# A change to a kernel

A Trainium2 kernel in raw Bass. Each change is traced through the code before it is run; then its result is given, and at the end why.

## The inputs

From the reference program:

~~~python
kernel_name = 'mk_seq_postln_d2_jaxref_r8_a6da7d'
~~~

The reference program's inputs, by name, type and shape:

~~~text
L0_attn_x: float32 [8, 512, 128]
L0_attn_w_qkv: float32 [384, 128]
L0_attn_w_fc: float32 [128, 128]
L0_attn_b_fc: float32 [128]
L0_attn_gamma: float32 [128]
L0_attn_beta: float32 [128]
L0_ffn_ln1_scale: float32 [128]
L0_ffn_ln1_shift: float32 [128]
L0_ffn_wq: float32 [128, 128]
L0_ffn_wk: float32 [128, 128]
L0_ffn_wv: float32 [128, 128]
L0_ffn_wo: float32 [128, 128]
L0_ffn_bo: float32 [128]
L0_ffn_ln2_scale: float32 [128]
L0_ffn_ln2_shift: float32 [128]
L0_ffn_gate_w: float32 [128, 8]
L0_ffn_w1: float32 [8, 128, 256]
L0_ffn_w2: float32 [8, 128, 256]
L0_ffn_w3: float32 [8, 256, 128]
L1_attn_Wq: float32 [128, 128]
L1_attn_Wk: float32 [128, 128]
L1_attn_Wv: float32 [128, 128]
L1_attn_Wr: float32 [128, 128]
L1_attn_u_bias: float32 [16, 8]
L1_attn_v_bias: float32 [16, 8]
L1_ffn_U1: float32 [128, 32]
L1_ffn_V1: float32 [32, 512]
L1_ffn_b1: float32 [512]
L1_ffn_U2: float32 [512, 32]
L1_ffn_V2: float32 [32, 128]
L1_ffn_b2: float32 [128]
~~~

## The kernel

This version passes the check below. Parts that the changes do not touch are left out, as marked.

~~~python
from contextlib import ExitStack
import concourse.bass as bass
from concourse import mybir
F32 = mybir.dt.float32
BF16 = mybir.dt.bfloat16
U32 = mybir.dt.uint32
F32R = mybir.dt.float32r
ACT = mybir.ActivationFunctionType
ALU = mybir.AluOpType
AX_X = mybir.AxisListType.X
P = 128
NB = 8
L = 512
NT = L // P
H = 16
DH = 8
G = 4
NG = H // G
NI = NB * NG
VW = DH + 1
# ... lines 21 to 26 stand in the diff
RANK = 32
EPS = 1e-5
HW = 16
BIG = -1e30
Q = 32
TG = G * NT
W = L + Q
HT = TG // 2
CW = HT * W + P - Q
class Chain:
    def __init__(self, eng, sem, n, per):
        self.eng, self.sem, self.n, self.per, self.k = eng, sem, n, per, 0
    def step(self, ins):
        self.k += 1
        ins.then_inc(self.sem, 1)
        self.eng.wait_ge(self.sem, self.n * self.per + self.k)
    def done(self):
        assert self.k == self.per, (self.k, self.per)
class Semaphores:
    def __init__(self, nc, earlier=None):
        self.nc, self.all = nc, []
        self.earlier = earlier
    def new(self, name):
        self.all.append(self.nc.alloc_semaphore(name))
        return self.all[-1]
    def block(self, ctx):
        if self.earlier is not None:
            self.nc.clear_and_free_semaphores(self.earlier.all)
        return ctx.enter_context(self.nc.Block())
    def finish(self):
        self.nc.clear_and_free_semaphores(self.all)
        self.nc.all_engine_barrier()
def row_on_all(v, width=P):
    return bass.AP(tensor=v.tensor, offset=v.offset, ap=[[0, P], [1, width]])
class Norm:
    def __init__(self, ctx, nc, sems, name):
        self.stats = ctx.enter_context(nc.sbuf_tensor(name + "_stats", [P, NT, 6], F32))
        self.mv = ctx.enter_context(nc.sbuf_tensor(name + "_mv", [P, NT, 2], F32))
        self.rstd = ctx.enter_context(nc.sbuf_tensor(name + "_rstd", [P, NT], F32))
        self.var_eps = ctx.enter_context(nc.sbuf_tensor(name + "_var_eps", [P, NT], F32))
        self.consts = ctx.enter_context(nc.sbuf_tensor(name + "_consts", [P, 2, NT], F32))
        self.consts_set = sems.new(name + "_consts_set")
# ... lines 69 to 73 left out
    def moments(self, dve, x, count):
# ... lines 75 to 77 left out
        dve.wait_ge(self.stats_ready, count)
# ... lines 79 to 82 left out
    def root(self, pool, count):
        pool.wait_ge(self.var_ready, count)
        pool.tensor_tensor(self.var_eps[:, :], self.mv[:, :, 1], self.consts[:, 0, :], ALU.add)\
            .then_inc(self.eps_added, 1)
        pool.wait_ge(self.eps_added, count)
# ... lines 88 to 93 left out
    def apply(self, dve, out, x, count):
        dve.wait_ge(self.rstd_ready, count)
# ... lines 96 to 99 left out
def phase_attention(nc, sems, x_in, w_qkvT, w_fcT, b_fc, gamma, beta, ident_in, x1_out, z1_out):
    SCALE = P ** -0.5
    with ExitStack() as ctx:
        def sb(name, shape, dt=F32):
            return ctx.enter_context(nc.sbuf_tensor("a_" + name, shape, dt))
# ... lines 105 to 108 left out
        ident = sb("ident", [P, P])
# ... lines 110 to 165 left out
        def _(sp):
            sp.dma_start(wqkv[:, :, :], w_qkvT.rearrange("d (c e) -> d c e", c=3)).then_inc(consts, 16)
            sp.dma_start(wfc[:, :], w_fcT).then_inc(consts, 16)
            sp.dma_start(ident[:, :], ident_in).then_inc(consts, 16)
# ... lines 170 to 214 left out
        def _(pe):
            def front(n, s, loads):
                pe.wait_ge(x_in_s[s], 16 * loads)
                for t in range(NT):
                    last = pe.transpose(ps[0][:, t * P:(t + 1) * P], x[:, s, t, :], ident[:, :])
# ... lines 220 to 315 left out
def phase_project(nc, sems, z_in, scale, shift, w_in, biases, tables, ident_in, stacks_out, v9_out, name,
                  positions=None):
    NC = len(w_in) - 1
    with ExitStack() as ctx:
        def sb(nm, shape, dt=F32):
            return ctx.enter_context(nc.sbuf_tensor(f"{name}_{nm}", shape, dt))
        def sem(nm):
            return sems.new(f"{name}_{nm}")
        w = sb("w", [P, NC + 1, P])
        sc = sb("scale", [P, 2])
        bias = sb("bias", [P, NC])
        ident = sb("ident", [P, P])
        z = sb("z", [P, 2, NT, P])
        zT = sb("zT", [P, L])
        part1 = sb("part1", [P, 2, NC, L], BF16)
        part2 = sb("part2", [P, 2, NC, L], BF16)
        part3 = sb("part3", [P, 2, NC, L], BF16)
        rest1 = sb("rest1", [P, NC, L])
        v9 = sb("v9", [P, 2, NT, H * VW])
        ps_zT = ctx.enter_context(nc.psum_tensor(f"{name}_ps_zT", [P, L], F32))
        ps_c = [ctx.enter_context(nc.psum_tensor(f"{name}_ps_c{c}", [P, L], F32)) for c in range(NC)]
        ps_v = ctx.enter_context(nc.psum_tensor(f"{name}_ps_v", [P, NT * P], F32))
        if positions is not None:
            w_rT, r_in, r_stack = positions
            wr = sb("wr", [P, P])
            r = sb("r", [P, 2, L])
            r_part = [sb(f"r_part{i}", [P, 2, L], BF16) for i in range(3)]
            r_rest = sb("r_rest", [P, 2, L])
            ps_r = ctx.enter_context(nc.psum_tensor(f"{name}_ps_r", [P, 2, L], F32))
            r_loaded = sem("r_loaded")
            r_ps = sem("r_ps")
            r_split = sem("r_split")
            r_stored = sem("r_stored")
        consts = sem("consts")
        z_loaded = [sem("z_loaded0"), sem("z_loaded1")]
        zT_ps = sem("zT_ps")
        zT_sb = sem("zT_sb")
        c_ps = sem("operands_ps")
        v_ps = sem("v_ps")
        v_sb = sem("v_sb")
        ones_set = sem("ones_set")
        part1_ready = sem("part1_ready")
        rest1_ready = sem("rest1_ready")
        part2_ready = sem("part2_ready")
        part3_ready = sem("part3_ready")
        stored = [sem("stored0"), sem("stored1")]
        pool_stored = sem("pool_stored")
        pool_slots = sem("pool_slots")
        v_stored = [sem("v_stored0"), sem("v_stored1")]
# ... lines 365 to 372 stand in the diff
            for t, which in enumerate(tables[c]):
                dst = stacks_out[c][n, DH * t:DH * t + DH, :, :].rearrange("d h n -> h d n")
                eng.dma_start(dst, parts[which][:, s, c, :]).then_inc(signal, 16)
        @block.sync
        def _(sp):
            for c in range(NC + 1):
                sp.dma_start(w[:, c, :], w_in[c]).then_inc(consts, 16)
            sp.dma_start(ident[:, :], ident_in).then_inc(consts, 16)
            if scale is not None:
                sp.dma_start(sc[:, 0:1], scale.rearrange("(d o) -> d o", o=1)).then_inc(consts, 16)
                sp.dma_start(sc[:, 1:2], shift.rearrange("(d o) -> d o", o=1)).then_inc(consts, 16)
            for c in range(NC):
                if biases[c] is not None:
                    sp.dma_start(bias[:, c:c + 1], biases[c].rearrange("(d o) -> d o", o=1)).then_inc(consts, 16)
            for s in range(2):
                sp.dma_start(z[:, s, :, :], z_in[s]).then_inc(z_loaded[s], 16)
                sp.sem_inc(stored[s], STORES)
                sp.sem_inc(v_stored[s], 16)
            if positions is not None:
                sp.dma_start(wr[:, :], w_rT).then_inc(r_loaded, 16)
                sp.dma_start(r[:, :, :].rearrange("p a t -> p (a t)"), r_in).then_inc(r_loaded, 16)
            with sp.Fori(0, NB // 2) as it:
                for s in range(2):
                    n = 2 * it + s
                    sp.wait_ge(zT_ps, n + 1)
                    sp.dma_start(z[:, s, :, :], z_in[(n + 2) % NB]).then_inc(z_loaded[s], 16)
                    sp.wait_ge(v_sb, n + 1)
                    sp.dma_start(v9_out[n], v9[:, s, :, :]).then_inc(v_stored[s], 16)
                    for c in range(NSP):
                        sp.wait_ge(part3_ready, NC * (n + 1) + c + 1)
                        term_stores(sp, n, s, c, stored[s])
            for s in range(2):
                sp.wait_ge(stored[s], STORES * (NB // 2 + 1))
                sp.wait_ge(v_stored[s], 16 * (NB // 2 + 1))
                sp.wait_ge(z_loaded[s], 16 * (NB // 2 + 1))
        @block.gpsimd
        def _(pool):
            for c in range(NC):
                if biases[c] is None:
                    pool.memset(bias[:, c:c + 1], 0.0).then_inc(ones_set, 1)
            pool.memset(v9[:, :, :, :], 1.0).then_inc(ones_set, 1)
            pool.sem_inc(pool_slots, 2)
            if positions is not None:
                pool.wait_ge(r_split, 5)
                for t, which in enumerate(TERMS_K):
                    pool.dma_start(r_stack[DH * t:DH * t + DH, :, :].rearrange("d h n -> h d n"),
                                   r_part[which][:, :, :].rearrange("p a t -> p (a t)")).then_inc(r_stored, 16)
            with pool.Fori(0, NB // 2) as it:
                for s in range(2):
# ... lines 422 to 424 left out
                    pool.wait_ge(pool_stored, POOL_STORES * (n + 1))
                    pool.sem_inc(pool_slots, 1)
            if positions is not None:
                pool.wait_ge(r_stored, 16 * len(TERMS_K))
        @block.tensor
        def _(pe):
            pe.wait_ge(consts, n_const)
            if positions is not None:
# ... lines 433 to 436 left out
            with pe.Fori(0, NB // 2) as it:
                for s in range(2):
                    n = 2 * it + s
                    pe.wait_ge(z_loaded[s], 16 * it + 16)
                    for t in range(NT):
                        last = pe.transpose(ps_zT[:, t * P:(t + 1) * P], z[:, s, t, :], ident[:, :])
# ... lines 443 to 452 left out
        def _(act):
            act.wait_ge(consts, n_const)
            act.wait_ge(ones_set, n_set)
            with act.Fori(0, NB // 2) as it:
                for s in range(2):
# ... lines 458 to 464 left out
                    act.wait_ge(stored[s], STORES * (it + 1))
# ... lines 466 to 472 left out
                    act.activation(v9[:, s, :, :].rearrange("p t (h v) -> p (t h) v", v=VW)[:, :, 0:DH],
                                   ps_v[:, :].rearrange("p (g d) -> p g d", d=DH), ACT.Copy).then_inc(v_sb, 1)
# ... lines 475 to 478 left out
        def _(dve):
            dve.sem_inc(rest1_ready, NC)
            dve.sem_inc(part3_ready, NC)
            if positions is not None:
# ... lines 483 to 509 left out
def phase_causal(nc, sems, qk_stacks, v9_in, mask_in, ident_in, ctx_out):
    SCALE = DH ** -0.5
    ROWS = 64
    KEYS = ((0,), (1, 3), (2,))
    OFF = {0: 0, 1: 512, 3: 896, 2: 1024}
# ... lines 515 to 518 left out
    SLOTS = 8
    AHEAD = 3
    FIRST = 5
    ROUNDS = NI // SLOTS
# ... lines 523 to 528 left out
    STORES = 16 * 2 * NT
    with ExitStack() as ctx:
        def sb(name, shape, dt=F32):
            return ctx.enter_context(nc.sbuf_tensor("c_" + name, shape, dt))
# ... lines 533 to 537 left out
        v9 = sb("v9", [P, SLOTS, NT, G * VW])
        halves32 = sb("halves32", [P, 4, P])
        halves = sb("halves", [P, 4, P], BF16)
        ident = sb("ident", [P, P])
        zeros = sb("zeros", [P, 512], BF16)
        mx_on = sb("mx_on", [P, 2, G * NT])
        mx_off = sb("mx_off", [P, 2, G * NT])
        mx = sb("mx", [P, 2, G * NT])
        mrow = sb("mrow", [G * NT, 2, 2, P], BF16)
# ... lines 547 to 554 left out
        loaded = [sem(f"loaded{i}") for i in range(SLOTS)]
# ... lines 556 to 571 left out
        def load(eng, n, s):
            b, g = n // NG, n % NG
            for e in range(2):
                eng.dma_start(qk[ROWS * e:ROWS * e + SK, s, :, :, :].rearrange("r c p t -> r c (p t)"),
                              qk_stacks.rearrange("c b r (g e p) t -> b g e r c (p t)", g=NG, e=2)[b, g, e])\
                    .then_inc(loaded[s], 16)
            eng.dma_start(v9[:, s, :, :], v9_in.rearrange("b p t (g v) -> b g p t v", g=NG)[b, g])\
                .then_inc(loaded[s], 16)
        def load_maxima(eng, s):
            for e in range(2):
                for r in range(2):
                    at = ROWS * e + SK + r
                    eng.dma_start(qk[at:at + 1, s, 0, :, :], mrow[2 * NT * e:2 * NT * e + 2 * NT, s % 2, r, :])\
# ... lines 585 to 592 left out
        def _(sp):
            def step(it, s, left):
# ... lines 595 to 599 left out
                for b in range(NT):
                    for e in range(2):
                        at = 32 * (NT - 1 - b if e else b)
                        sp.dma_start(ctx_out.rearrange("n (e p) r i -> n e r p i", e=2)[n, e][:, :, b * P:(b + 1) * P],
                                     osb[at:at + VW, s % 2, :, e, :])\
                            .then_inc(stored[s % 2], 16)
            for c, src in enumerate((ident_in, mask_in)):
                for half in range(2):
                    for e in range(2):
                        sp.dma_start(halves32[ROWS * e:ROWS * e + ROWS, 2 * c + half, :],
                                     src[ROWS * half:ROWS * half + ROWS, :]).then_inc(consts, 16)
            sp.dma_start(ident[:, :], ident_in).then_inc(consts, 16)
            for s in range(2):
                sp.sem_inc(stored[s], 2 * STORES)
# ... lines 614 to 617 left out
            for s in range(SLOTS):
                sp.wait_ge(loaded[s], LOADS * ROUNDS)
                sp.wait_ge(m_loaded[s], 64 * ROUNDS)
            for s in range(2):
                sp.wait_ge(stored[s], STORES * (NI // 2 + 2))
        @block.tensor
        def _(pe):
            def row_tiles(n, s, p, t, turned=False):
# ... lines 626 to 630 left out
                for i, (b, lo, hi) in enumerate(ROW_FILLS[t]):
                    width = (hi - lo) * P
                    for e in range(2):
                        at = slice(ROWS * e, ROWS * e + SK)
                        last = pe.matmul(ps[:, e, to:to + width], qk[at, s, 0, p, b * P:(b + 1) * P],
                                         qk[at, s, 1, p, lo * P:hi * P], start=(t > 0 or i == 0), stop=(t > 0),
                                         skip_group_check=True)
                    to += width
                if t == 0:
                    for one, what, lo in ((one_low, mask_low, 0), (one_high, mask_high, ROWS)):
                        for e in range(2):
                            at = slice(ROWS * e, ROWS * e + ROWS)
                            last = pe.matmul(ps[:, e, :].rearrange("i (b j) -> i b j", b=NT)[:, :, lo:P],
                                             halves[at, one, :],
                                             halves[at, what, lo:P].unsqueeze(1).broadcast_to([ROWS, NT, P - lo]),
                                             start=False, stop=(one == one_high), skip_group_check=True)
# ... lines 647 to 649 left out
            def turn_maxima(n, s):
                pe.wait_ge(max_ready, n + 1)
                return pe.transpose(ps_rows[1][0:G * NT, 0, AT:AT + P], mx[:, s % 2, :], ident[:, :])
            def key_tiles(n, s, p, f):
                e, c = FILLS[f]
                ps = ps_keys[f % BANKS]
                at = slice(ROWS * e, ROWS * e + SK + 2)
                pe.wait_ge(exp_done, NF * (2 * n + p) + f + 1)
                to = 0
                for j in KEYS[c]:
                    last = pe.matmul(ps[:, to:to + WIDTH[j]], qk[at, s, 1, p, j * P:(j + 1) * P],
                                     qk[at, s, 0, p, j * P:L],
# ... lines 662 to 664 left out
            def sums(n, s, p):
                for r in range(NT + 1):
                    for i in range(NT):
                        e, b, j = (0, i, r) if r <= i else (1, NT - 1 - i, r - i - 1)
                        h, at = 2 * e + p, 2 * p + e
                        last = pe.matmul(ps_out[32 * i:32 * i + VW, at * P:(at + 1) * P],
                                         v9[:, s, j, h * VW:(h + 1) * VW],
# ... lines 672 to 674 left out
            def step(it, s, left):
                n = SLOTS * it + s
                s1, s2, s3, s4 = ((s + i) % SLOTS for i in (1, 2, AHEAD, AHEAD + 1))
                for p in range(2):
# ... lines 679 to 692 left out
                    else:
                        nxt = (n + 1, s1, 0)
                        if left >= AHEAD + 1:
                            pe.wait_ge(loaded[s4], LOADS * (it + (s + AHEAD + 1) // SLOTS + 1))
# ... lines 697 to 706 left out
                    sums(n, s, p)
# ... lines 708 to 710 left out
            for n in range(AHEAD):
                pe.wait_ge(loaded[n], LOADS)
# ... lines 713 to 715 left out
            pe.wait_ge(loaded[AHEAD], LOADS)
# ... lines 717 to 722 left out
        def _(act):
            def exponentials(n, p, f):
                e, c = FILLS[f]
                width = sum(WIDTH[j] for j in KEYS[c])
                at = OFF[KEYS[c][0]]
                act.wait_ge(keys_ps, NF * (2 * n + p) + f + 1)
                act.activation(probs[:, p, e, at:at + width], ps_keys[f % BANKS][:, 0:width], ACT.Exp, scale=SCALE)\
                    .then_inc(exp_done, 1)
            def take(n, s, uses):
                act.wait_ge(pair_done, 2 * n + 4)
                act.wait_ge(stored[s % 2], STORES * (uses + 2))
# ... lines 734 to 745 left out
            take(NI - 1, SLOTS - 1, NI // 2 - 1)
# ... lines 747 to 769 left out
        def _(dve):
            def maxima(n, s, p, t, turned=False):
# ... lines 772 to 777 left out
                else:
                    at = 0
                    for b, lo, hi in ROW_FILLS[t]:
                        width = (hi - lo) * P
                        last = dve.tensor_reduce(off[:, :, NT * p + b], ps[:, :, at:at + width], AX_X, ALU.max)
                        at += width
# ... lines 784 to 790 left out
            def split_maxima(n, s):
                turned = ps_rows[1][0:G * NT, 0, AT:AT + P]
# ... lines 793 to 829 left out
def phase_merge(nc, sems, ctx_in, x_in, w_in, b_in, ident_in, base_out, z_out, name):
    with ExitStack() as ctx:
        def sb(nm, shape, dt=F32):
            return ctx.enter_context(nc.sbuf_tensor(f"{name}_{nm}", shape, dt))
# ... lines 834 to 838 left out
        ident = sb("ident", [P, P])
        heads = sb("heads", [P, P, DH])
# ... lines 841 to 874 left out
        def _(sp):
            sp.dma_start(den[:, :], ctx_in.rearrange("n h r t -> (n h) r t")[:, DH, :]).then_inc(den_loaded, 16)
            for n in range(NB):
                sums = ctx_in.rearrange("(b g) h r t -> b g h r t", g=NG)[n].rearrange("g h r t -> (g h) r t")
                sp.dma_start(num[:, n, :], sums[:, 0:DH, :]).then_inc(num_loaded[n], 16)
# ... lines 880 to 887 left out
        def _(act):
            act.dma_start(ident[:, :], ident_in).then_inc(ident_loaded, 16)
# ... lines 890 to 930 left out
        def _(pe):
            def invert(n):
                if n >= SETS:
                    pe.wait_ge(cT_ready, n - SETS + 1)
                pe.matmul(ps_inv[n % SETS][:, :], heads[:, H * n:H * (n + 1), :].rearrange("p h d -> p (h d)"),
# ... lines 936 to 952 left out
        def _(dve):
# ... lines 954 to 958 left out
            dve.tensor_copy(heads[:, :, :], ident[:, :].unsqueeze(2).broadcast_to([P, P, DH])).then_inc(heads_set, 1)
# ... lines 960 to 962 left out
            for n in range(NB):
# ... lines 964 to 970 left out
                src = xb if b_in is not None else x
                dve.tensor_tensor(xa[:, n, :, :], ps[n % SETS][:, :].rearrange("p (t d) -> p t d", t=NT),
                                  src[:, n, :, :], ALU.add).then_inc(xa_ready, 1)
# ... lines 974 to 981 left out
def phase_experts(nc, sems, z_in, base_in, scale, shift, gate_in, w1_in, w2_in, w3_in, iota_in, ident_in,
                  weights_out, x_out):
    with ExitStack() as ctx:
        def sb(name, shape, dt=F32):
            return ctx.enter_context(nc.sbuf_tensor("e_" + name, shape, dt))
# ... lines 987 to 996 left out
        ident = sb("ident", [P, P])
# ... lines 998 to 1067 left out
        def _(sp):
# ... lines 1069 to 1096 left out
            sp.dma_start(ident[:, :], ident_in).then_inc(consts, 16)
# ... lines 1098 to 1133 left out
        def _(pe):
            HALVES = ((0, 0), (0, 1), (1, 0))
            def route(n, s, load_count):
                pe.wait_ge(z_loaded[s], load_count)
                for t in range(NT):
                    last = pe.transpose(ps_t[:, t * P:(t + 1) * P], z[:, s, t, :], ident[:, :])
# ... lines 1140 to 1145 left out
            def turn_weights(n):
                pe.wait_ge(weight_ready, n + 1)
                for t in range(NT):
                    last = pe.transpose(ps_s[0:NE, t * P:(t + 1) * P], weight[:, t, :], ident[:, :])
                last.then_inc(rows_ps, 1)
            def turn_sums(n):
                pe.wait_ge(yT_sb, n + 1)
                for t in range(NT):
                    last = pe.transpose(ps_t[:, t * P:(t + 1) * P], yT[:, t * P:(t + 1) * P], ident[:, :])
                last.then_inc(y_ps, 1)
            def up(w, ps, e, s, ready):
                for k in range(KH):
                    for i, (a, b) in enumerate(HALVES):
# ... lines 1159 to 1238 left out
        def _(dve):
# ... lines 1240 to 1320 left out
            for i, (w, halves) in enumerate(((w1, w1_halves), (w2, w2_halves))):
# ... lines 1322 to 1331 left out
def phase_last(nc, sems, x_in, u1T_in, v1_in, b1_in, u2_in, v2_in, b2_in, ident_in, out):
    KF = FF // P
    assert KF * RANK == P
    with ExitStack() as ctx:
        def sb(name, shape, dt=F32):
            return ctx.enter_context(nc.sbuf_tensor("f_" + name, shape, dt))
# ... lines 1338 to 1346 left out
        ident = sb("ident", [P, P])
# ... lines 1348 to 1360 left out
        loaded = [sem("loaded0"), sem("loaded1")]
# ... lines 1362 to 1383 left out
        def _(sp):
            for s in range(2):
                sp.dma_start(x[:, s, :, :], x_in[s]).then_inc(loaded[s], 16)
            sp.dma_start(ident[:, :], ident_in).then_inc(consts, 16)
# ... lines 1388 to 1396 left out
            def load(n, s):
                sp.wait_ge(xb_ready, n - 1)
                sp.dma_start(x[:, s, :, :], x_in[n]).then_inc(loaded[s], 16)
# ... lines 1400 to 1429 left out
        def _(pe):
            def turn(n, s, loads):
                pe.wait_ge(loaded[s], 16 * loads)
                for t in range(NT):
                    last = pe.transpose(ps_xT[:, t * P:(t + 1) * P], x[:, s, t, :], ident[:, :])
# ... lines 1435 to 1465 left out
            pe.wait_ge(uv_sb, 1)
            hidden(0, 0)
            reduced(0)
            steps(step, pe)
        @block.scalar
        def _(act):
            def gelus(n):
                for k in range(KF):
                    act.wait_ge(h_ps, KF * n + k + 1)
                    act.activation(hT[:, k, :], ps_h[k][:, :], ACT.Gelu_apprx_tanh, bias=b1[:, k:k + 1])\
                        .then_inc(h_sb, 1)
            act.wait_ge(consts, N_CONST)
            gelus(0)
            with act.Fori(1, NB) as n:
                gelus(n)
        @block.vector
        def _(dve):
            def turned(n, s):
                dve.wait_ge(xT_ps, n + 1)
                dve.tensor_copy(xT[:, s, :], ps_xT[:, :]).then_inc(xT_sb, 1)
            def copy_reduced(n):
                dve.wait_ge(q_ps, n + 1)
                dve.tensor_copy(qT[:, :], ps_q[:, :]).then_inc(q_sb, 1)
            def step(it, s, left):
                n = 2 * it + s
                if left >= 2:
                    turned(n + 2, s)
                dve.wait_ge(y_ps, n + 1)
                dve.wait_ge(xb_ready, n + 1)
                dve.tensor_tensor(t1[:, s, :, :], ps_y[:, :].rearrange("p (t d) -> p t d", t=NT),
                                  xb[:, n, :, :], ALU.add).then_inc(y_read, 1)
                if left >= 1:
                    copy_reduced(n + 1)
                dve.wait_ge(y_read, n + 2)
                norm.moments(dve, t1[:, s, :, :], n + 1)
                dve.wait_ge(stored[s], 16 * (it + 1))
                norm.apply(dve, y[:, s, :, :], t1[:, s, :, :], n + 1).then_inc(out_ready, 1)
            dve.sem_inc(y_read, 1)
            turned(0, 0)
            turned(1, 1)
            dve.wait_ge(uv_ps, 1)
# ... lines 1507 to 1513 stand in the diff
    BANKS = 3
    STEP = 4
    ROWS = 64
    LOWEST = -3.0e38
    assert NBK == HT + 1 and NBK % BANKS == 0 and STEP == NG
    with ExitStack() as ctx:
        def sb(name, shape, dt=F32):
            return ctx.enter_context(nc.sbuf_tensor("r_" + name, shape, dt))
        def sem(name):
            return sems.new("r_" + name)
        def bank(name):
# ... lines 1525 to 1531 stand in the diff
        wide = sb("wide", [P, 2, 2, CW])
        shifted = sb("shifted", [P, 2, TG, L])
        mx = sb("mx", [P, TG])
        probs = sb("probs", [P, 2, NT, L])
        osb = sb("osb", [P, G, P])
        ps_wide = [bank(f"ps_wide{i}") for i in range(BANKS)]
        ps_ac = [bank("ps_ac0"), bank("ps_ac1")]
        ps_keys = [bank("ps_keys0"), bank("ps_keys1")]
        ps_out = bank("ps_out")
        consts = sem("consts")
        pad_set = sem("pad_set")
        loaded = [sem("loaded0"), sem("loaded1")]
        qv_loaded = [sem("qv_loaded0"), sem("qv_loaded1")]
        r_loaded = sem("r_loaded")
        wide_ps = sem("wide_ps")
        wide_sb = sem("wide_sb")
        sent = [[sem(f"sent{s}{c}") for c in range(2)] for s in range(2)]
        skewed = [[sem(f"skewed{s}{c}") for c in range(2)] for s in range(2)]
        ac_ps = sem("ac_ps")
        ac_used = sem("ac_used")
        marks = sem("marks")
        bank_marks = sem("bank_marks")
        s_ready = sem("scores_ready")
        keys_ps = sem("keys_ps")
        exp_done = sem("exp_done")
        head_done = sem("head_done")
        out_sb = sem("out_sb")
        stored = sem("stored")
        block = sems.block(ctx)
        def steps(step, eng):
            for j in range(STEP):
                step(0, j, j == 0, 4)
            with eng.Fori(1, NB - 1) as it:
                for j in range(STEP):
                    step(it, j, False, 4)
            for j in range(STEP):
                step(NB - 1, j, False, STEP - 1 - j)
        def uses(it, j):
# ... lines 1570 to 1585 stand in the diff
                sp.dma_start(shifted[:, j % 2, HT * c:HT * (c + 1), :],
                             bass.AP(tensor=src.tensor, offset=src.offset + P - 1, ap=[[CW - 1, P], [W, HT], [1, L]]))\
                    .then_inc(skewed[j % 2][c], 16)
            def after(it, j, by):
                return it + (j + by) // STEP, (j + by) % STEP
            def step(it, j, first, left):
                n = STEP * it + j
                if left >= 1:
                    sp.wait_ge(head_done, G * n + 2)
                    load(*after(it, j, 1))
                if not first:
                    store(n - 1)
                if left >= 1:
                    if not first:
                        sp.wait_ge(keys_ps, TG * n)
                    fetch(*after(it, j, 1), 1)
                if left >= 2:
                    sp.wait_ge(keys_ps, TG * n + HT)
                    fetch(*after(it, j, 2), 0)
                if left >= 4:
                    sp.wait_ge(wide_ps, 2 * NBK * (n + 3))
                    load_queries(*after(it, j, 4))
            def store(n):
                sp.wait_ge(out_sb, n + 2)
                for b in range(NT):
                    sp.dma_start(ctx_out[n, :, :, b * P:(b + 1) * P].rearrange("h r i -> r h i"),
                                 osb[Q * b:Q * b + VW, :, :]).then_inc(stored, 16)
            load_queries(0, 0)
            load_queries(0, 1)
            sp.dma_start(ident[:, :], ident_in).then_inc(consts, 16)
            for s in range(2):
                sp.dma_start(r[ROWS * s:ROWS * s + SK, :, :, :],
                             r_stack.rearrange("r (o g h) t -> g r o h t", g=2, h=G)[s]).then_inc(r_loaded, 16)
            sp.wait_ge(pad_set, 3)
            load(0, 0)
            sp.sem_inc(stored, 64)
            for c in range(2):
                fetch(0, 0, c)
            sp.wait_ge(wide_ps, 2 * NBK)
            load_queries(0, 2)
            fetch(0, 1, 0)
            sp.wait_ge(wide_ps, 4 * NBK)
            load_queries(0, 3)
# ... lines 1629 to 1636 stand in the diff
            sp.wait_ge(r_loaded, 32)
            sp.wait_ge(stored, 64 * (NI + 1))
        @block.tensor
        def _(pe):
            def wide_bank(n, g, s, c, bk):
                ps = ps_wide[bk % BANKS]
                turn = 2 * NBK * n + NBK * c + bk
                if not isinstance(turn, int) or turn >= BANKS:
                    pe.wait_ge(wide_sb, turn - (BANKS - 1))
                    pe.sem_inc(bank_marks, 1)
                lo, hi = BANK * bk, min(BANK * bk + BANK, CW)
                rows = slice(ROWS * s, ROWS * s + SK)
                for v in range(HT):
                    u = HT * c + v
                    h, b = u // NT, u % NT
                    for a in range(P // Q):
                        q0 = b * P + a * Q
                        start = W * v + P - Q - Q * a
                        split = start + q0 + Q
                        for one, frm, to in ((0, start, split), (1, split, start + W)):
                            frm, to = max(frm, lo), min(to, hi)
# ... lines 1658 to 1664 stand in the diff
            def content_tile(n, s, u):
                h, b = u // NT, u % NT
                pe.wait_ge(ac_used, TG * n + u + 1)
                pe.matmul(ps_ac[u % 2][:, :], qu[:, s, h, b * P:(b + 1) * P], k[:, s, h, :], start=True, stop=True)\
                    .then_inc(ac_ps, 1)
            def turn_tile(n, s, u):
                pe.wait_ge(s_ready, TG * n + u + 1)
                pe.wait_ge(exp_done, TG * n + u + 1)
                for j in range(NT):
                    last = pe.transpose(ps_keys[u % 2][:, j * P:(j + 1) * P],
                                        shifted[:, s, u, j * P:(j + 1) * P], ident[:, :])
                last.then_inc(keys_ps, 1)
            def value_head(n, s, h):
                pe.wait_ge(exp_done, TG * n + NT * (h + 1) + 2)
                if h == 0:
                    pe.wait_ge(out_sb, n + 1)
                for j in range(NT):
                    for b in range(NT):
                        last = pe.matmul(ps_out[Q * b:Q * b + VW, h * P:(h + 1) * P],
                                         v9[:, s, j, h * VW:(h + 1) * VW], probs[:, h % 2, j, b * P:(b + 1) * P],
                                         start=(j == 0), stop=(j == NT - 1), skip_group_check=True)
                last.then_inc(head_done, 1)
            def step(it, j, first, left):
                n, s = STEP * it + j, j % 2
                for u in range(TG):
                    if u + 2 < TG:
# ... lines 1691 to 1702 stand in the diff
                    if u == 1 and not first:
                        value_head(n - 1, 1 - s, G - 1)
                    if u % NT == 1 and u > NT:
                        value_head(n, s, u // NT - 1)
            pe.wait_ge(consts, 16)
            for ps in (ps_out, *ps_wide):
                for j in range(NT):
                    last = pe.transpose(ps[:, j * P:(j + 1) * P], ident[:, :], ident[:, :])
# ... lines 1711 to 1721 stand in the diff
            value_head(NI - 1, 1, G - 1)
        @block.scalar
        def _(act):
            def copy_wide(n, s, c, bk):
                act.wait_ge(wide_ps, 2 * NBK * n + NBK * c + bk + 1)
                lo, hi = BANK * bk, min(BANK * bk + BANK, CW)
                act.activation(wide[:, s, c, lo:hi], ps_wide[bk % BANKS][:, 0:hi - lo], ACT.Copy).then_inc(wide_sb, 1)
            def send(n, s, c):
                act.wait_ge(wide_sb, 2 * NBK * n + NBK * (c + 1))
                dst = skew_dram[s][c]
                act.dma_start(bass.AP(tensor=dst.tensor, offset=dst.offset, ap=[[CW, P], [1, CW]]),
                              wide[:, s, c, :]).then_inc(sent[s][c], 16)
            def take_sums(n):
                act.wait_ge(head_done, G * (n + 1) + 2)
                act.wait_ge(stored, 64 * (n + 1))
                act.activation(osb[:, :, :].rearrange("p h i -> p (h i)"), ps_out[:, :], ACT.Copy)\
                    .then_inc(out_sb, 1)
            def step(it, j, first, left):
                n, s = STEP * it + j, j % 2
                for u in range(TG):
                    h, b = u // NT, u % NT
                    if b == 0:
                        act.wait_ge(head_done, G * n + h + 1)
                    act.wait_ge(keys_ps, TG * n + u + 1)
                    act.activation(probs[:, h % 2, :, b * P:(b + 1) * P],
                                   ps_keys[u % 2][:, :].rearrange("p (j i) -> p j i", j=NT), ACT.Exp,
                                   scale=SCALE).then_inc(exp_done, 1)
                    if left >= 2:
                        c, bk = u // HT, u % HT
                        if bk == 0:
                            act.wait_ge(sent[s][c], 16 * uses(it, j))
                        copy_wide(n + 2, s, c, bk)
                        if bk == HT - 1:
                            copy_wide(n + 2, s, c, HT)
                            send(n + 2, s, c)
                    if u == 2 and not first:
                        take_sums(n - 1)
            act.sem_inc(exp_done, 2)
            act.sem_inc(out_sb, 1)
            for n in range(2):
                for c in range(2):
                    for bk in range(NBK):
                        copy_wide(n, n, c, bk)
                    send(n, n, c)
            steps(step, act)
            take_sums(NI - 1)
        @block.vector
        def _(dve):
            def step(it, j, first, left):
                n, s = STEP * it + j, j % 2
                for u in range(TG):
                    if u % HT == 0:
                        dve.wait_ge(skewed[s][u // HT], 16 * uses(it, j))
                    dve.wait_ge(ac_ps, TG * n + u + 1)
                    dve.sem_inc(marks, 1)
                    dve.tensor_tensor_reduce(out=shifted[:, s, u, :], in0=ps_ac[u % 2][:, :],
                                             in1=shifted[:, s, u, :], scale=1.0, scalar=LOWEST,
                                             op0=ALU.add, op1=ALU.max, accum_out=mx[:, u:u + 1])\
                        .then_inc(ac_used, 1)
                    take_maximum(n, s, u)
            def take_maximum(n, s, u):
# ... lines 1783 to 1789 stand in the diff
            dve.sem_inc(head_done, 2)
            dve.sem_inc(ac_used, 2)
            steps(step, dve)
def program(nc, x, w_qkvT, w_fcT, b_fc, gamma, beta, ln1_scale, ln1_shift, wq, wk, wv, wo, bo, ln2_scale,
            ln2_shift, gate_w, w1, w2, w3, rel_wqT, rel_wkT, rel_wvT, rel_wrT, u_bias, v_bias, u1T, v1, b1, u2,
            v2, b2, ident, mask, maskT, iota, positions, half, out):
    def dram(name, shape, dt=F32):
        return nc.dram_tensor(name, shape, dt, kind="Internal").ap()
# ... lines 1798 to 1804 stand in the diff
    r_stack = dram("r_stack", (SK, H, 2 * L), BF16)
    skew = [[dram(f"skew{s}_{c}", (P * CW,)) for c in range(2)] for s in range(2)]
    sems = Semaphores(nc)
# ... lines 1808 to 1814 stand in the diff
    phase_merge(nc, sems, sums[0], x1, wo, bo, ident, base, z2, "m")
    sems = Semaphores(nc, sems)
# ... lines 1817 to 1825 stand in the diff
    phase_last(nc, sems, x3, u1T, v1, b1, u2, v2, b2, ident, out)
    sems.finish()
_PLAIN = ("L0_attn_x", "L0_attn_b_fc", "L0_attn_gamma", "L0_attn_beta", "L0_ffn_ln1_scale", "L0_ffn_ln1_shift",
          "L0_ffn_wq", "L0_ffn_wk", "L0_ffn_wv", "L0_ffn_wo", "L0_ffn_bo", "L0_ffn_ln2_scale",
          "L0_ffn_ln2_shift", "L0_ffn_gate_w", "L0_ffn_w1", "L0_ffn_w2", "L0_ffn_w3", "L1_ffn_V1",
          "L1_ffn_U2", "L1_ffn_V2", "L1_ffn_b2")
_TURNED = ("L0_attn_w_qkv", "L0_attn_w_fc", "L1_attn_Wq", "L1_attn_Wk", "L1_attn_Wv", "L1_attn_Wr",
           "L1_ffn_U1")
_FLAT = ("L1_attn_u_bias", "L1_attn_v_bias")
_ORDER = ("L0_attn_x", "L0_attn_w_qkv", "L0_attn_w_fc", "L0_attn_b_fc", "L0_attn_gamma", "L0_attn_beta",
          "L0_ffn_ln1_scale", "L0_ffn_ln1_shift", "L0_ffn_wq", "L0_ffn_wk", "L0_ffn_wv", "L0_ffn_wo",
          "L0_ffn_bo", "L0_ffn_ln2_scale", "L0_ffn_ln2_shift", "L0_ffn_gate_w", "L0_ffn_w1", "L0_ffn_w2",
          "L0_ffn_w3", "L1_attn_Wq", "L1_attn_Wk", "L1_attn_Wv", "L1_attn_Wr", "L1_attn_u_bias",
          "L1_attn_v_bias", "L1_ffn_U1", "L1_ffn_V1", "L1_ffn_b1", "L1_ffn_U2", "L1_ffn_V2", "L1_ffn_b2",
          "ident", "mask", "maskT", "iota", "positions", "half")
def constants():
    import numpy as np
    i = np.arange(P)
    mask = np.where(i[None, :] > i[:, None], np.float32(BIG), np.float32(0))
    freq = (np.float32(1) / np.float32(10000) ** (np.arange(0, P, 2, dtype=np.float32) / np.float32(P)))
    angle = np.arange(-(L - 1), L, dtype=np.float32)[:, None] * freq.astype(np.float32)[None, :]
    r = np.zeros((2 * L - 1, P), np.float32)
    r[:, 0::2] = np.sin(angle)
    r[:, 1::2] = np.cos(angle)
    rows = np.zeros((2 * L, P), np.float32)
    rows[0:L] = r[L - 1:]
    rows[L + 1:] = r[:L - 1]
    upper = np.arange(L) % (2 * HW) >= HW
    half = np.where(np.arange(2 * SK)[:, None] >= SK, upper, ~upper).astype(np.float32)
    return {"ident": np.eye(P, dtype=np.float32), "mask": mask, "maskT": np.ascontiguousarray(mask.T),
            "iota": np.arange(NE, dtype=np.float32), "positions": np.ascontiguousarray(rows.T),
            "half": half}
def kernel(**inputs):
    import numpy as _np
    import concourse.bacc as _bacc
    from concourse import mybir as _mybir
    from concourse.bass_utils import run_bass_kernel_spmd as _run
    laid = dict(constants())
    for name in _PLAIN:
        laid[name] = _np.ascontiguousarray(inputs[name])
    for name in _TURNED:
# ... lines 1867 to 1881 left out
~~~

## The check

Each version is built for the chip and then run in the instruction-level simulator with its race detector on. The run must end, and the outputs must be finite and agree with the reference within bounds. A version can fail by a data race, a semaphore race, a deadlock, NaN or inf, wrong values, a read of memory that it has not written, or a refusal by the build. The simulator fills memory that was never written with NaN and refuses most reads of bytes that still belong to an earlier tile.

## Change 1, to the kernel above

~~~diff
--- before.py
+++ after.py
@@ -21,6 +21,7 @@
 TERMS_Q = (0, 0, 0, 1, 1, 2)
 TERMS_K = (0, 1, 2, 0, 1, 0)
 SK = DH * len(TERMS_Q)
+PARTS = (0, 1, 2)
 NE = 8
 HID = 256
 FF = 512
@@ -365,8 +366,8 @@
         n_const = 16 * (NC + 2 + (2 if scale is not None else 0) + sum(b is not None for b in biases))
         n_set = 1 + sum(b is None for b in biases)
         NSP = NC - 1
-        STORES = 16 * len(TERMS_Q) * NSP
-        POOL_STORES = 16 * len(TERMS_Q)
+        STORES = 16 * len(tables[0]) * NSP
+        POOL_STORES = 16 * len(tables[0])
         block = sems.block(ctx)
         def term_stores(eng, n, s, c, signal):
             parts = (part1, part2, part3)
@@ -1507,7 +1508,7 @@
             dve.tensor_copy(uv[:, :], ps_h[0][:, :]).then_inc(uv_sb, 1)
             copy_reduced(0)
             steps(step, dve)
-def phase_relative(nc, sems, qu_stacks, qv_stacks, k_stacks, v9_in, r_stack, ident_in, skew_dram, ctx_out):
+def phase_relative(nc, sems, qu_parts, qv_parts, k_parts, v9_in, r_stack, ident_in, skew_dram, ctx_out):
     SCALE = DH ** -0.5
     BANK = 512
     NBK = -(-CW // BANK)
@@ -1525,7 +1526,7 @@
             return ctx.enter_context(nc.psum_tensor("r_" + name, [P, 512], F32))
         qu = sb("qu", [P, 2, G, L], BF16)
         k = sb("k", [P, 2, G, L], BF16)
-        qv = sb("qv", [P, G, L + 2], BF16)
+        qv = sb("qv", [P, G * L + 2], BF16)
         r = sb("r", [P, NG // 2, G, 2 * L], BF16)
         v9 = sb("v9", [P, 2, NT, G * VW])
         ident = sb("ident", [P, P])
@@ -1570,16 +1571,27 @@
             return (STEP // 2) * it + j // 2 + 1
         @block.sync
         def _(sp):
+            def stack_queries(dst, at, src, it, j, signal):
+                rows = src.rearrange("b r (g h) t -> b g r h t", h=G)[it, j]
+                for part, times in enumerate((3, 2, 1)):
+                    one = rows[DH * part:DH * part + DH]
+                    sp.dma_start(dst[at:at + DH * times],
+                                 bass.AP(tensor=one.tensor, offset=one.offset, ap=[[0, times], *one.ap]))\
+                        .then_inc(signal, 16)
+                    at += DH * times
+            def stack_keys(dst, at, src, it, j, signal):
+                rows = src.rearrange("b r (g h) t -> b g r h t", h=G)[it, j]
+                for count in (3, 2, 1):
+                    sp.dma_start(dst[at:at + DH * count], rows[0:DH * count]).then_inc(signal, 16)
+                    at += DH * count
             def load(it, j):
-                for dst, src in ((qu, qu_stacks), (k, k_stacks)):
-                    sp.dma_start(dst[0:SK, j % 2, :, :],
-                                 src.rearrange("b r (g h) t -> b g r h t", h=G)[it, j]).then_inc(loaded[j % 2], 16)
+                stack_queries(qu[:, j % 2, :, :], 0, qu_parts, it, j, loaded[j % 2])
+                stack_keys(k[:, j % 2, :, :], 0, k_parts, it, j, loaded[j % 2])
                 sp.dma_start(v9[:, j % 2, :, :], v9_in.rearrange("b p t (g v) -> b g p t v", g=NG)[it, j])\
                     .then_inc(loaded[j % 2], 16)
             def load_queries(it, j):
                 at = ROWS * (j % 2)
-                sp.dma_start(qv[at:at + SK, :, 0:L], qv_stacks.rearrange("b r (g h) t -> b g r h t", h=G)[it, j])\
-                    .then_inc(qv_loaded[j % 2], 16)
+                stack_queries(qv[:, 0:G * L].rearrange("r (h t) -> r h t", h=G), at, qv_parts, it, j, qv_loaded[j % 2])
             def fetch(it, j, c):
                 sp.wait_ge(sent[j % 2][c], 16 * uses(it, j))
                 src = skew_dram[j % 2][c]
@@ -1629,8 +1641,8 @@
             steps(step, sp)
             store(NI - 1)
             for s in range(2):
-                sp.wait_ge(loaded[s], 48 * (NI // 2))
-                sp.wait_ge(qv_loaded[s], 16 * (NI // 2))
+                sp.wait_ge(loaded[s], 112 * (NI // 2))
+                sp.wait_ge(qv_loaded[s], 48 * (NI // 2))
                 for c in range(2):
                     sp.wait_ge(sent[s][c], 16 * (NI // 2))
                     sp.wait_ge(skewed[s][c], 16 * (NI // 2))
@@ -1658,7 +1670,7 @@
                             if frm < to:
                                 at = frm - start + L - Q - q0
                                 last = pe.matmul(ps[Q * a:Q * a + Q, frm - lo:to - lo],
-                                                 qv[rows, h, q0 + one:q0 + one + Q],
+                                                 qv[rows, h * L + q0 + one:h * L + q0 + one + Q],
                                                  r[rows, g // 2, h, at:at + to - frm],
                                                  start=True, stop=True, skip_group_check=True)
                 last.then_inc(wide_ps, 1)
@@ -1691,12 +1703,12 @@
                         content_tile(n, s, u + 2)
                     elif left >= 1:
                         if u + 2 == TG:
-                            pe.wait_ge(loaded[1 - s], 48 * uses(it + (j + 1) // STEP, (j + 1) % STEP))
+                            pe.wait_ge(loaded[1 - s], 112 * uses(it + (j + 1) // STEP, (j + 1) % STEP))
                         content_tile(n + 1, 1 - s, u + 2 - TG)
                     turn_tile(n, s, u)
                     if left >= 2:
                         if u == 0:
-                            pe.wait_ge(qv_loaded[s], 16 * (uses(it, j) + 1))
+                            pe.wait_ge(qv_loaded[s], 48 * (uses(it, j) + 1))
                         wide_bank(n + 2, (j + 2) % NG, s, u // HT, u % HT)
                         if u % HT == HT - 1:
                             wide_bank(n + 2, (j + 2) % NG, s, u // HT, HT)
@@ -1711,11 +1723,11 @@
             pe.wait_ge(pad_set, 3)
             pe.wait_ge(r_loaded, 32)
             for n in range(2):
-                pe.wait_ge(qv_loaded[n], 16)
+                pe.wait_ge(qv_loaded[n], 48)
                 for c in range(2):
                     for bk in range(NBK):
                         wide_bank(n, n, n, c, bk)
-            pe.wait_ge(loaded[0], 48)
+            pe.wait_ge(loaded[0], 112)
             content_tile(0, 0, 0)
             content_tile(0, 0, 1)
             steps(step, pe)
@@ -1783,7 +1795,7 @@
                 dve.wait_ge(ac_used, TG * n + u + 3)
                 dve.tensor_scalar(shifted[:, s, u, :], shifted[:, s, u, :], mx[:, u:u + 1], None,
                                   ALU.subtract).then_inc(s_ready, 1)
-            dve.memset(qv[:, :, L:L + 2], 0.0).then_inc(pad_set, 1)
+            dve.memset(qv[:, G * L:G * L + 2], 0.0).then_inc(pad_set, 1)
             for stack in (qu, k):
                 dve.memset(stack[:, :, :, :].rearrange("p s h t -> p (s h t)").bitcast(F32), 0.0)\
                     .then_inc(pad_set, 1)
@@ -1798,7 +1810,7 @@
     tokens = (NB, P, NT, P)
     x1, z1, base, z2, x2, x3 = (dram(name, tokens) for name in ("x1", "z1", "base", "z2", "x2", "x3"))
     qk_stacks = dram("qk_stacks", (2, NB, SK, H, L), BF16)
-    stacks = [qk_stacks[0], qk_stacks[1]] + [dram(f"stack{i}", (NB, SK, H, L), BF16) for i in range(2, 5)]
+    parts = [dram(f"parts{i}", (NB, DH * len(PARTS), H, L), BF16) for i in range(3)]
     v9 = [dram(f"v9_{i}", (NB, P, NT, H * VW)) for i in range(2)]
     sums = [dram(f"sums{i}", (NI, G, VW, L)) for i in range(2)]
     weights = dram("weights", (NB, 1, NE * L))
@@ -1808,7 +1820,7 @@
     phase_attention(nc, sems, x, w_qkvT, w_fcT, b_fc, gamma, beta, ident, x1, z1)
     sems = Semaphores(nc, sems)
     phase_project(nc, sems, z1, ln1_scale, ln1_shift, [wq, wk, wv], [None, None], [TERMS_Q, TERMS_K], ident,
-                  stacks[0:2], v9[0], "b", (rel_wrT, positions, r_stack))
+                  [qk_stacks[0], qk_stacks[1]], v9[0], "b", (rel_wrT, positions, r_stack))
     sems = Semaphores(nc, sems)
     phase_causal(nc, sems, qk_stacks, v9[0], mask, ident, sums[0])
     sems = Semaphores(nc, sems)
@@ -1817,9 +1829,9 @@
     phase_experts(nc, sems, z2, base, ln2_scale, ln2_shift, gate_w, w1, w2, w3, iota, ident, weights, x2)
     sems = Semaphores(nc, sems)
     phase_project(nc, sems, x2, None, None, [rel_wqT, rel_wqT, rel_wkT, rel_wvT], [u_bias, v_bias, None],
-                  [TERMS_Q, TERMS_Q, TERMS_K], ident, stacks[2:5], v9[1], "d")
+                  [PARTS, PARTS, PARTS], ident, parts, v9[1], "d")
     sems = Semaphores(nc, sems)
-    phase_relative(nc, sems, stacks[2], stacks[3], stacks[4], v9[1], r_stack, ident, skew, sums[1])
+    phase_relative(nc, sems, *parts, v9[1], r_stack, ident, skew, sums[1])
     sems = Semaphores(nc, sems)
     phase_merge(nc, sems, sums[1], x2, ident, None, ident, None, x3, "n")
     sems = Semaphores(nc, sems)
~~~

### Trace

1. Hunks in order.
 - `PARTS = (0, 1, 2)` is new.
 - `STORES` and `POOL_STORES` in `phase_project` take `len(tables[0])` (semaphores `stored`, `pool_stored`).
 - `phase_relative` takes `qu_parts, qv_parts, k_parts`.
 - `qv` becomes `[P, G * L + 2]` instead of `[P, G, L + 2]`.
 - `load` and `load_queries` go through `stack_queries` and `stack_keys`, touching `qu`, `k`, `qv`, `loaded`, `qv_loaded`.
 - Waits go from 48 to 112 on `loaded` and from 16 to 48 on `qv_loaded`.
 - The stationary operand of the wide matmul becomes `qv[rows, h * L + q0 + one:...]`.
 - The pad memset moves to `qv[:, G * L:G * L + 2]`.
 - DRAM `stacks` is replaced by `parts` of `(NB, 24, H, L)`, and the calls follow.

2. Store counts. `term_stores` loops over `tables[c]`, one `then_inc(signal, 16)` each. Phase "b": NC = 2, NSP = 1, both tables have 6 entries, so STORES = 96 as before. Phase "d": four weights, NC = 3, NSP = 2, three entries per table, so STORES = 16*3*2 = 96 and POOL_STORES = 48. The seed `sp.sem_inc(stored[s], STORES)` and the final wait `STORES * (NB // 2 + 1)` use the same name: 96 + 4*96 = 480 on each slot. The pool's call to `term_stores` is in lines left out; its wait is `POOL_STORES * (n + 1)`, and any of the three tables gives 48 per item. These counts close.

3. DRAM contents after "d". Store t goes to rows `DH * t:DH * t + DH` of `stacks_out[c][n]`, from `parts[which]`, with which = t. Rows 0-7 hold part1, 8-15 part2, 16-23 part3; 24 rows are all written for every n and all 16 heads. Names are `parts0..2`, three tensors for `tables` of three, unpacked by `*parts` in the order u-query, v-query, key, matching `[u_bias, v_bias, None]`. The call that reads them starts after the sync engine's waits on `stored` and the pool's on `pool_stored`. Phase "b" gets `[qk_stacks[0], qk_stacks[1]]`, the same two APs as before. No use of `stacks` remains in the printed program.

4. Do the stacked rows match the term tables? `TERMS_Q = (0, 0, 0, 1, 1, 2)`: `stack_queries` writes part 0 three times to rows 0-23, part 1 twice to 24-39, part 2 once to 40-47. `TERMS_K = (0, 1, 2, 0, 1, 0)`: `stack_keys` writes rows 0:24 (0,1,2), then 0:16 (0,1), then 0:8 (0), ending at 48 = SK. Both orders match, and r_stack is still TERMS_K.

5. Are the new DMA operands legal? The source is `[[0, times], *one.ap]`, shape (times, 8, 4, 512); the destination is (8*times, 4, 512). Element counts agree: 3*8*2048 = 24*2048. A shape difference of this kind already stands in `term_stores`, (16, 8, 512) against (128, 512). The step of 0 is on the source; the Trainium skill's DMA page lets a source repeat and forbids only a repeated destination. The destination steps partitions in dim 0 alone, and the rearranged view of `qv` splits only the free dimension. Heads and t of a source row are contiguous, 2048 elements, so merging leaves three source dims. Few engines may be used for `times` = 3, yet the semaphore still reaches 16. In the loop `it` is a register value, and `one.offset` must carry it; an AP is described by its tensor, offset and dims, so the copy of all three keeps the index, unless the builder holds the dynamic part elsewhere. No printed line shows that; it remains a risk only.

6. `loaded`: 3 + 3 + 1 DMAs of 16 make 112. PE at start waits 112 on slot 0. For n = 0, u = 6: `loaded[1]`, uses(0, 1) = 1, 112. For n = 1, slot 0 with uses(0, 2) = 2, 224. For n = 30, the last item is slot 1 at 16 uses, 1792, equal to `112 * (NI // 2)`. Could the next load of a slot fill an earlier count? `load` of n+1 waits `head_done >= G * n + 2`, which with the seed 2 means item n-1's four heads are done, and those follow PE's full wait for item n-1. Only one set is in flight per slot, so 112 more means all seven landed.

7. `qv_loaded`: three DMAs make 48. PE waits 48 per slot for n = 0, 1; at n = 0, u = 0 it waits 48*(1+1) = 96 for item 2. At n = 29 the wait is for item 31, slot 1: uses(7, 1) = 15, so 48*16 = 768, equal to the final wait. `load_queries` of item n+4 waits `wide_ps >= 2 * NBK * (n + 3)`, so item n+2's 18 banks have been multiplied; the reads of that slot are finished and its count was complete. The initial loads of items 2 and 3 wait 18 and 36 in the same way. No overwrite, no ambiguous count, no cycle.

8. The pad. Formerly each head had its own two zero columns; now only the end does. Which reads pass a head's end? The largest q0 is 3*128 + 96 = 480; with `one` = 1 the operand is columns h*512+481 to h*512+512. Column 512 is the first query of head h+1 for h < 3, and the zero pad for h = 3. Are these bytes written? All four heads come with the same DMAs, covered by the 48; the pad is covered by `pe.wait_ge(pad_set, 3)`. Finite, ordered data, not NaN.

9. Does the foreign query then alter a score? It is output row q = 31 of that tile, in columns from `split = start + q0 + Q`, start+512 to start+543. `fetch` reads partition p at `P - 1` with step `CW - 1`: columns W*v + 127 - p onward, 512 of them. With p = 32a + q and start = W*v + 96 - 32a, the first is start + 31 - q. For q = 31 the read is start to start+511, stopping one short of the foreign columns. For q = 30 it is start+1 to start+512, and row 30 in the second part uses query 511, within the head. For smaller q0 the next query is inside the head. So the foreign products are stored in the skew buffer and never fetched; the numbers agree with the zero-padded version.

10. Memset and DMA overlap. `load_queries(0, 0)` is issued before `pad_set`. It writes columns 0:2048 of `qv`; the memset writes 2048:2050. Disjoint bytes. `load(0, 0)` into `qu`/`k` comes after `sp.wait_ge(pad_set, 3)`, three memsets. Rows 48-127 of `qu` and `k` stay zero for the 128-row content matmul.

11. Space: a `qv` row falls from 4112 to 4100 bytes, a multiple of 4. Matmul operand `qv[rows, ...]` is 48 partitions by 32 bf16 columns, at starts 0 or 64, as `r[rows, ...]`.

12. Weighing. Counts, stacking order and ordering close. The riskiest new read is column 512 of a head, now the next head's; it closes by the fetch with step `CW - 1`, which stops at start+511 for row 31. The residual doubt is the builder's treatment of the hand-built AP with a register offset. The forecast is a pass.

Verdict before the run: it passes the check (chance of passing: 87 in 100).

### Result

The version passed the check.

## Why change 1 passed

A near version failed with a semaphore race:

~~~text
SemaphoreRace: PE (I-10355) waits for semaphore $102 r_loaded0 >= 48, which can be met by SP (I-9354) (incremented it to 16), SP (I-9355) (incremented it to 32), SP (I-9356) (incremented it to 48) and also by SP (I-9358) (incremented it to 80), SP (I-9359) (incremented it to 96), SP (I-9360) (incremented it to 112): on hardware the wait may pass after either.
~~~

From that version to this one:

~~~diff
--- before.py
+++ after.py
@@ -1642,5 +1642,5 @@
             store(NI - 1)
             for s in range(2):
-                sp.wait_ge(loaded[s], 48 * (NI // 2))
+                sp.wait_ge(loaded[s], 112 * (NI // 2))
                 sp.wait_ge(qv_loaded[s], 48 * (NI // 2))
                 for c in range(2):
@@ -1704,5 +1704,5 @@
                     elif left >= 1:
                         if u + 2 == TG:
-                            pe.wait_ge(loaded[1 - s], 48 * uses(it + (j + 1) // STEP, (j + 1) % STEP))
+                            pe.wait_ge(loaded[1 - s], 112 * uses(it + (j + 1) // STEP, (j + 1) % STEP))
                         content_tile(n + 1, 1 - s, u + 2 - TG)
                     turn_tile(n, s, u)
@@ -1728,5 +1728,5 @@
                     for bk in range(NBK):
                         wide_bank(n, n, n, c, bk)
-            pe.wait_ge(loaded[0], 48)
+            pe.wait_ge(loaded[0], 112)
             content_tile(0, 0, 0)
             content_tile(0, 0, 1)
~~~

The easiest place to break was the count on `loaded`. One `load` used to add 48: three DMAs of 16. Now `stack_queries` issues three, `stack_keys` three and the `v9` load one, so a slot gains 112. This version waits for exactly that: `pe.wait_ge(loaded[0], 112)` and `112 * uses(...)`.

The near version kept 48 on these lines. Its message says the wait for `r_loaded0 >= 48` can be met by I-9354 to I-9356 and also by I-9358 to I-9360. The waiting line is `pe.wait_ge(loaded[0], 48)`: the PE's other waits on slot 0 ask for 48 times two uses or more. Seven transfers share the semaphore, so any 48 of the 112 would release the PE before all of `qu`, `k` and `v9` had landed. The rule comes from the message; the Trainium skill's DMA page agrees that a partial count does not tell which bytes have landed. It also warns against DMAs in flight sharing a semaphore, but a wait for the whole sum needs every share.

No later set can fill the count: `load` of item n+1 follows `sp.wait_ge(head_done, G * n + 2)`, which with the seed of 2 means item n-1 in that slot is finished. The last count is 112 * 16 = 1792 on both sides.

The trace in hindsight. One detail is false: step 6 places the wait of item 0 at u = 6, but `TG` is G * NT = 16, so `u + 2 == TG` holds at u = 14. Its counts do not depend on that and stand. Step 6 decided it: seven DMAs make 112, and one set is in flight per slot. Step 7 does the same for `qv_loaded` at 48, and step 9 closes the read past a head's end through the fetch, row 31 stopping at start+511. The result settles for the simulator the doubt in step 5 about a hand-built AP copying `one.offset` under a loop register. Step 2 left the pool's store call open, since it stands in omitted lines; its count is consistent with the pass. No chip run is shown.

To carry over. When one DMA is split into several that signal the same semaphore, recount every wait on it as the full sum per use, in the first, looped and final waits, and check that the next use's increments are ordered after that wait or after the increments it counts.
